# A change to a kernel

A Trainium2 kernel in raw Bass. Each change is traced through the code before it is run; then its result is given, and at the end why.

## The inputs

From the reference program:

~~~python
kernel_name = 'mk_decoder_postln_d1_seqx_r8_446aa3'
~~~

The reference program's inputs, by name, type and shape:

~~~text
x: float32 [8, 256, 128]
ctx_1024: float32 [8, 512, 128]
mask_BxS2_bk0: bool [8, 512]
L0_attn_q_proj_weight: float32 [128, 128]
L0_attn_k_proj_weight: float32 [128, 128]
L0_attn_v_proj_weight: float32 [128, 128]
L0_attn_o_proj_weight: float32 [128, 128]
L0_xattn_g1: float32 [128]
L0_xattn_b1: float32 [128]
L0_xattn_g2: float32 [128]
L0_xattn_b2: float32 [128]
L0_xattn_Wq: float32 [128, 1024]
L0_xattn_Wkv: float32 [128, 2048]
L0_xattn_Wout: float32 [1024, 128]
L0_ffn_w_router: float32 [128, 8]
L0_ffn_w1: float32 [8, 128, 256]
L0_ffn_w3: float32 [8, 128, 256]
L0_ffn_w2: float32 [8, 256, 128]
L0_ffn_sw1: float32 [128, 256]
L0_ffn_sw3: float32 [128, 256]
L0_ffn_sw2: float32 [256, 128]
~~~

## The kernel

This version passes the check below. Parts that the changes do not touch are left out, as marked.

~~~python
from contextlib import ExitStack
import concourse.bass as bass
from concourse import mybir
ALU = mybir.AluOpType
ACT = mybir.ActivationFunctionType
AX = mybir.AxisListType
F32 = mybir.dt.float32
F32R = mybir.dt.float32r
U8 = mybir.dt.uint8
U32 = mybir.dt.uint32
P = 128
BANK = 512
SLOTS = 3
O_BANK = 2 * SLOTS
# ... lines 15 to 18 left out
class Order:
    def __init__(self, batches, units, starts, beyond=()):
        self.batches, self.beyond = batches, beyond
        due = []
        for kind, (count, first, *step) in starts.items():
            for i in range(count):
                at = first + i * (step[0] if step else units / count)
                due.append((at % units, kind, int(-(at // units)), i))
        due.sort(key=lambda d: d[0])
        self.times = [d[0] for d in due]
        self.steps = [d[1:] for d in due]
        assert all(-1 <= rel <= 1 for _, rel, _ in self.steps)
    def has(self, kind, batch):
        return 0 <= batch < self.batches + (kind in self.beyond)
    def run(self, emit, between=None, done=(), left=()):
        between = between or {}
        for w in range(-1, self.batches + 1):
            inserted = sorted(between.get(w, ()), key=lambda x: x[0])
            for at, (kind, rel, i) in zip(self.times, self.steps):
                while inserted and inserted[0][0] <= at:
                    inserted.pop(0)[1]()
                b = w + rel
                if self.has(kind, b) and not (w == -1 and kind in done) and (kind, b) not in left and (kind, b, i) not in left:
                    emit(kind, b, b % 2, i)
            for _, insert in inserted:
                insert()
class Turns:
    def __init__(self, order, kinds, places, shift=0):
        self.order, self.places, self.shift = order, places, shift
        self.mine = [s for s in order.steps if s[0] in kinds]
        assert len(self.mine) % places == 0
        self.at = {(kind, i): n for n, (kind, _, i) in enumerate(self.mine)}
    def place(self, kind, i):
        return (self.at[kind, i] + self.shift) % self.places
    def before(self, kind, batch, i):
        while True:
            n = self.at[kind, i]
            rel = self.mine[n][1]
            kind, rel2, i = self.mine[n - self.places]
            batch = batch + (rel2 - rel - (n < self.places))
            if self.order.has(kind, batch):
                return kind, batch, i
            if batch < -2:
                return None
def hold(dve, place):
    dve.memset(place, 0.0)
def wait(engine, semaphore, count):
    if not isinstance(count, int) or count > 0:
        engine.wait_ge(semaphore, count)
def decoder_layer(nc, x, ctx, mask, wq, wk, wv, wo, g1, b1, g2, b2, xwq, xwkv, xwout,
                  w_router, w1, w3, w2, sw1, sw3, sw2, out):
    B, S, D = x.shape
    C = ctx.shape[1]
    T = S // P
    CT = C // P
    KT = CT + T
    KEYS = C + S
    SH = 16
    SD = D // SH
    SG = 4
    XH = 16
    XD = xwq.shape[1] // XH
    PAIRS = XH // 2
    INNER = XH * XD
    E, _, HID = w1.shape
    HB = HID // P
    NE = E + 1
    assert D == P and XD == 64 and SD == 8 and S == 2 * P and HB == 2
    top = ExitStack()
    def sem(name):
        return top.enter_context(nc.semaphore(name))
    def sb(stack, name, shape, dt=F32):
        return stack.enter_context(nc.sbuf_tensor(name, shape, dt))
    with top:
        ps = top.enter_context(nc.psum_tensor("ps", [P, 8, BANK], F32))
        def slot(s, n=2 * BANK, at=0):
            return ps[:, 2 * s:2 * s + 2, :].rearrange("p a b -> p (a b)")[:, at:at + n]
        ident = sb(top, "ident", [P, P])
        ones = sb(top, "ones", [P, S])
        state = sb(top, "state", [P, B * T, D])
# ... lines 99 to 114 left out
        m.xwkv, m.xwout, m.w_router, m.w1, m.w3, m.w2 = xwkv, xwout, w_router, w1, w3, w2
        m.sw1, m.sw3, m.sw2, m.B, m.S, m.D = sw1, sw3, sw2, B, S, D
        m.T, m.C, m.CT, m.KT, m.KEYS, m.SH = T, C, CT, KT, KEYS, SH
        m.SD, m.SG, m.XH, m.XD, m.PAIRS, m.INNER = SD, SG, XH, XD, PAIRS, INNER
        m.E, m.NE, m.HID, m.HB, m.ident, m.ones = E, NE, HID, HB, ident, ones
        m.state, m.stats, m.gb, m.w_rt = state, stats, gb, w_rt
        m.keep_all, m.wk_hi, m.wk_lo, m.wv_hi, m.wv_lo = keep_all, wk_hi, wk_lo, wv_hi, wv_lo
        m.wq_hi, m.wq_lo, m.wout = wq_hi, wq_lo, wout
        m.loaded_up, m.loaded_rest_up, m.loaded_down = sem("loaded_up"), sem("loaded_rest_up"), sem("loaded_down")
        m.out = out
        m.loaded_rest, m.loaded_ctx = sem("loaded_rest"), sem("loaded_ctx")
# ... lines 126 to 132 stand in the diff
        r = between_stages(nc, sem, sb, top, m)
        c = cross_attention(nc, sem, sb, ps, slot, m, r, x_mem, early, a.last_use)
        x_mem.close()
        e_mem = ExitStack()
        e = experts(nc, sem, sb, ps, slot, m, r, c, e_mem)
        def steps(emit, kind, count, at, apart):
            return [(at + i * apart, lambda i=i: emit(kind, 0, 0, i)) for i in range(count)]
        last = B - 1
        ahead = [("H", 0, i) for i in range(r.AHEAD)]
        with nc.Block() as block:
# ... lines 143 to 149 left out
            def _(pool):
                emit, more = c.gpsimd(pool), e.gpsimd(pool)
                a.gpsimd(pool, {last: steps(emit, "N1", 5, 0, 1) + steps(emit, "N2", 5, 9, 1),
# ... lines 153 to 198 stand in the diff
    B, S, T, D, E, NE, HID, HB = m.B, m.S, m.T, m.D, m.E, m.NE, m.HID, m.HB
    r.FIRST, r.AHEAD = 3, 2
    r.BEFORE_EXP, r.STEPS = 12, 18
    r.xt = sb(mem, "xt", [P, 2, S])
# ... lines 203 to 207 left out
    tiles = B * T
    r.logits = sb(mem, "logits", [P, tiles, E])
    r.index = sb(mem, "index", [P, tiles, E])
    r.best = sb(mem, "best", [P, 2, tiles])
    r.first = sb(mem, "first", [P, tiles])
    r.chosen = sb(mem, "chosen", [P, 2, tiles, E])
# ... lines 214 to 220 stand in the diff
    r.xt_copied, r.xh_done, r.x_ready = sem("r_xt_copied"), sem("r_xh_done"), sem("r_x_ready")
    r.logits_out = sem("r_logits_out")
    return r
def self_attention(nc, sem, sb, ps, m, mem):
    B, S, D, T, C, CT, KT = m.B, m.S, m.D, m.T, m.C, m.CT, m.KT
    SH, SD, SG, INNER = m.SH, m.SD, m.SG, m.INNER
    ident, state, gb = m.ident, m.state, m.gb
# ... lines 228 to 232 left out
    RING = 8
# ... lines 234 to 242 left out
        sb(mem, n, [P, SG, 4, 32], F32R) for n in ("aq_hi", "aq_lo", "ak_hi", "ak_lo"))
# ... lines 244 to 251 left out
    k_parts = sb(mem, "k_parts", [P, SG, S], F32R)
    q_parts = sb(mem, "q_parts", [P, 2, S], F32R)
    q_head = sb(mem, "q_head", [P, 4, S], F32R)
    vals = sb(mem, "vals", [P, 2, T, SH, 32])
# ... lines 256 to 273 left out
    full = {k: sem(f"a_{k}_full") for k in ("T", "K", "Q", "V", "S", "PT", "R", "OUT")}
# ... lines 275 to 286 left out
    heads_ready = sem("a_heads_ready")
    def taken(kind, batch, i):
        if kind == "PT":
            return (pt_dve if i % 2 else pt_act), batch * (SH // 2) + i // 2 + 1
        semaphore, per, steps = {
            "T": (x_ready, 1, 1), "K": (k_ready, SG, 1), "Q": (q_ready, SG, 1), "V": (v_ready, T, 1),
            "S": (masked_ready, SH * T, T), "R": (rsum_t_ready, SG, 1), "OUT": (added, 1, 1)}[kind]
        return semaphore, batch * per + (i + 1) * steps
# ... lines 295 to 297 left out
    dve_order = Order(B, SH, {
        "S": (SH, -0.5), "K": (SG, -3.5), "Q": (SG, -4.25), "PT": (SH // 2, 5.5),
        "XLO": (1, -5.25), "RECIP": (SG, 5.75), "NORM": (SG, 10), "OUT": (1, 23.5),
        "V": (T, -4.5)})
    act_order = Order(B, SH, {
        "EXP": (SH, 3), "PT": (SH // 2, 6.75), "K": (SG, -1.75), "Q": (SG, -3), "R": (SG, 11.25),
        "T": (1, -3.5)})
    pool_order = Order(B, SH, {
        "Q_HEAD": (SH, 1.25), "WIDE": (SG, 10.75), "SPLIT": (3, 6.5)})
# ... lines 307 to 329 left out
    def gpsimd(pool, between=None):
# ... lines 331 to 339 left out
        def emit(kind, b, par, i):
            if kind == "Q_HEAD":
                g = i // HG
                pool.wait_ge(q_ready, b * SG + g + 1)
                wait(pool, full["S"], b * SH + i - 3)
                pool.tensor_tensor(q_head[:, i % 4, :], q_parts[:, g % 2, :].bitcast(F32),
                                   head_of[:, i % HG:i % HG + 1].broadcast_to([P, S]),
                                   ALU.mult).then_inc(q_head_ready, 1)
            if kind == "SPLIT":
                hi, lo, whole, at = splits[i]
                cols, src = bass.ds(b * P, P), whole[:, bass.ds(b * P + at, P)]
                pool.wait_ge(loaded_kv, 32)
                pool.tensor_copy(hi[:, cols], src).then_inc(cross_hi, 1)
                pool.wait_ge(cross_hi, b * 3 + i + 1)
                pool.tensor_tensor(lo[:, cols], src, hi[:, cols].bitcast(F32), ALU.subtract).then_inc(cross_lo, 1)
            if kind == "WIDE":
                n = b * SG + i
                wait(pool, full["R"], n - 1)
                pool.wait_ge(rsum_ready, n + 1)
                src = rsum[:, i % 2, :, :].rearrange("p t h -> p (t h)").unsqueeze(2)
                pool.tensor_tensor(rsum_wide[:, i % 2, :, :, :].rearrange("p t h c -> p (t h) c"),
                                   m.ones[:, :].rearrange("p (a c) -> p a c", c=32),
                                   src.broadcast_to([P, T * HG, 32]), ALU.mult).then_inc(wide_ready, 1)
        pool_order.run(emit, between)
    def scalar(act, between=None):
# ... lines 365 to 367 left out
        nc.scalar.activation(wide_of(aq_hi), bank(0), ACT.Copy, scale=-SCALE).then_inc(wt_hi_done, 1)
# ... lines 369 to 402 left out
    def vector(dve, between=None):
# ... lines 404 to 411 left out
        for rows, col in ((slice(32, 64), 0), (slice(96, 128), 0), (slice(64, 96), 1), (slice(96, 128), 1)):
# ... lines 413 to 434 left out
                dve.tensor_tensor(xt_lo[:, par, :], bank(banks.place("T", 0), S),
                                  xt_hi[:, par, :].bitcast(F32), ALU.subtract).then_inc(x_ready, 1)
# ... lines 437 to 486 left out
    def tensor(pe, between=None):
# ... lines 488 to 567 left out
    def last_use(n):
        _, _, kind, i = max((-rel, at, k, i) for at, (k, rel, i) in enumerate(banks.mine) if banks.place(k, i) == n)
        return taken(kind, B - 1, i)
    a = Shared()
    a.sync, a.gpsimd, a.scalar, a.vector, a.tensor, a.last_use = sync, gpsimd, scalar, vector, tensor, last_use
    return a
# ... lines 574 to 587 stand in the diff
    e.vals = sb(mem, "xvals", [P, 2, KT, 4 * XD])
    e.k_parts = sb(mem, "xk_parts", [P, 2, 2, KEYS], F32R)
    e.q_parts = sb(mem, "xq_parts", [P, 2, 2, 2, S], F32R)
    return e
def cross_attention(nc, sem, sb, ps, slot, m, r, mem, early, last_use):
    B, S, D, T, C, CT, KT, KEYS = m.B, m.S, m.D, m.T, m.C, m.CT, m.KT, m.KEYS
    XH, XD, PAIRS = m.XH, m.XD, m.PAIRS
    ident, state, stats, gb, E = m.ident, m.state, m.stats, m.gb, m.E
    UNITS = XH * T
    Q_SCALE = -float(XD) ** -0.5
    ctx_in, bar, normed, y, k_raw, y_hi, y_lo = (
        early.ctx_in, early.bar, early.normed, early.y, early.k_raw, early.y_hi, early.y_lo)
    vals, k_parts, q_parts, moments = early.vals, early.k_parts, early.q_parts, early.moments
# ... lines 601 to 614 left out
    powers = sem("x_powers")
# ... lines 616 to 618 left out
    full = {k: sem(f"x_{k}_full") for k in ("TC", "TX", "K", "Q", "V", "S", "PT", "R", "OUT")}
    yc_ready, yx_ready = sem("x_yc_ready"), sem("x_yx_ready")
    yh_done, y_split = sem("x_yh_done"), sem("x_y_split")
# ... lines 622 to 633 left out
    heads_ready = sem("x_heads_ready")
    added = sem("x_added")
    def taken(kind, batch, i):
        if kind == "PT":
            return (pt_dve if i % 2 else pt_act), batch * (UNITS // 2) + i // 2 + 1
        if kind == "Q":
            return q_lo_done, batch * XH + 2 * i + 2
        if kind == "TX" and batch >= 2:
            return r.xt_copied, batch - 1
        if kind == "TC" and batch >= 2:
            return r.logits_out, batch - 1
        semaphore, per = {
            "TC": (yc_ready, 1), "TX": (yx_ready, 1), "K": (k_out, PAIRS), "V": (v_ready, PAIRS),
            "S": (masked_ready, UNITS), "R": (rsum_t_ready, PAIRS), "OUT": (added, 1)}[kind]
        return semaphore, batch * per + i + 1
# ... lines 649 to 652 left out
    dve_order = Order(B, UNITS, {
        "S": (UNITS, -1.75), "Q": (PAIRS, -6), "HI": (XH, -4), "RECIP": (PAIRS, 2.5),
        "NORM": (PAIRS, 9.25), "PT": (UNITS // 2, 2.25), "OUT": (1, 38.5), "NORMED": (KT, -17.5, 0.5),
        "BAR": (1, -26), "Y": (1, -11), "TWICE": (XH, -5),
        "STATS": (KT, -32, 0.75), "NORM1": (2, -23.5, 0.75),
        "NORM2": (1, 47), "XHI": (1, 51), "LOGITS": (1, 52)})
    act_order = Order(B, UNITS, {
        "K": (PAIRS, -5), "Q": (PAIRS, -6.75), "V": (PAIRS, -3.25), "R": (PAIRS, 5.5),
        "PT": (UNITS // 2, 1.25), "EXP": (UNITS, -1), "TC": (1, -12.5), "TX": (1, -14)}, beyond=("TX",))
    pool_order = Order(B, UNITS, {
        "LO": (XH, -5.5), "WIDE": (PAIRS, 2.75), "Y": (1, -13), "N1": (5, -30.5, 1), "N2": (5, -24.5, 1),
        "N3": (5, 40, 1), "XLO": (1, 53)})
    slots = Turns(pe_order, full, SLOTS, 1)
# ... lines 666 to 671 left out
            semaphore, per = {"LO": (k_ready, XH), "Y": (y_split, 1), "WIDE": (wide_ready, PAIRS),
                              "XLO": (r.x_ready, 1)}[kind]
# ... lines 674 to 747 left out
    def scalar(act):
        def emit(kind, b, par, i):
            if kind in ("TC", "TX") and b < B:
                act.wait_ge(m.loaded_rest, 16 * 7)
                act.wait_ge(full[kind], b + 1)
                wait(act, y_split, b)
# ... lines 754 to 759 stand in the diff
                wait(act, r.logits_out, b - 3)
                nc.scalar.activation(r.xt[:, par, :], slot(slots.place("TX", 0), S, BANK), ACT.Copy
                                     ).then_inc(r.xt_copied, 1)
            if kind == "K":
                act.wait_ge(full["K"], b * PAIRS + i + 1)
                wait(act, k_ready, b * XH + 2 * i)
                nc.scalar.activation(k_raw[:, :], slot(slots.place("K", i), KEYS), ACT.Copy).then_inc(k_out, 1)
            if kind == "Q":
                act.wait_ge(full["Q"], b * PAIRS + i + 1)
                wait(act, full["S"], b * UNITS + 4 * (i - 1))
                for h in range(2):
                    rows = slice(h * XD, (h + 1) * XD)
# ... lines 772 to 799 left out
    def vector(dve):
        def emit(kind, b, par, i):
# ... lines 802 to 871 left out
                dve.tensor_tensor_reduce(masked[:, i % 4, :], slot(slots.place("S", i), KEYS), bar[:, par, :], 1.0, 3e38,
                                         ALU.add, ALU.min, low[:, i % 4:i % 4 + 1]).then_inc(masked_ready, 1)
# ... lines 874 to 901 left out
            if kind == "NORM2":
                dve.wait_ge(r.scaled, b + 1)
                for j in range(T):
                    tokens = state[:, b * T + j, :]
# ... lines 906 to 917 left out
    def tensor(pe):
        wk_hi, wk_lo, wv_hi, wv_lo = m.wk_hi, m.wk_lo, m.wv_hi, m.wv_lo
        def emit(kind, b, par, i):
            if kind in full:
                s = slots.place(kind, i)
                earlier = slots.before(kind, b, i)
                if earlier:
                    wait(pe, *taken(*earlier))
                    if earlier[0] == "TC":
                        pe.wait_ge(yc_ready, min(earlier[1] + 1, B))
                else:
                    for n in (2 * s, 2 * s + 1):
                        pe.wait_ge(*last_use(n))
            if kind in ("TC", "TX") and b < B:
# ... lines 932 to 937 stand in the diff
                    last = nc.tensor.transpose(slot(s, P, BANK + j * P), state[:, (b - 2) * T + j, :], ident[:, :])
            if kind == "TC" and b >= 2:
                pe.wait_ge(r.xt_copied, b - 1)
# ... lines 941 to 948 left out
            if kind == "K":
                pe.wait_ge(y_split, b + 1)
                wh, wl = (a[:, i * P:(i + 1) * P] for a in (wk_hi, wk_lo))
# ... lines 952 to 957 left out
            if kind == "Q":
                pe.wait_ge(y_split, b + 1)
                wh, wl = (a[:, i * P:(i + 1) * P] for a in (m.wq_hi, m.wq_lo))
# ... lines 961 to 1022 left out
    def sync(sp):
# ... lines 1024 to 1029 left out
        for b in range(2, B):
            sp.wait_ge(normed_ready, KT * (b - 1))
            sp.wait_ge(m.loaded_ctx, 16 * b)
            sp.dma_start(ctx_in[:, b % 2, :, :], ctx_rows[b]).then_inc(m.loaded_ctx, 16)
    c = Shared()
    c.first_contexts = first_contexts
    c.sync, c.gpsimd, c.scalar, c.vector, c.tensor = sync, gpsimd, scalar, vector, tensor
    c.pe_order, c.dve_order, c.act_order, c.pool_order = pe_order, dve_order, act_order, pool_order
# ... lines 1038 to 1043 stand in the diff
        b, _, _, kind, i = max(uses, key=lambda u: (u[0] - u[1], u[2]))
        return taken(kind, b, i)
    c.last_user = last_user
    return c
def experts(nc, sem, sb, ps, slot, m, r, c, mem):
    B, S, D, T, E, NE, HID, HB = m.B, m.S, m.D, m.T, m.E, m.NE, m.HID, m.HB
# ... lines 1050 to 1103 stand in the diff
            if kind == "UP":
                whole, hi, lo, e = up(i)
                if i == 0:
                    for n in range(E):
# ... lines 1108 to 1119 stand in the diff
                pool.wait_ge(measured, b + 1)
                wait(pool, normalized, b)
                pool.tensor_tensor(n_gap[:, :], me, mo, ALU.subtract)
                pool.tensor_tensor(n_var[:, :], ve, vo, ALU.add)
                pool.tensor_tensor(n_sum[:, :], me, mo, ALU.add).then_inc(link, 1)
# ... lines 1125 to 1127 left out
                pool.tensor_scalar(n_mean[:, :], n_sum[:, :], 0.5, None, ALU.mult).then_inc(link, 1)
                pool.wait_ge(link, b * LINKS + 2)
                pool.tensor_tensor(n_var[:, :], n_var[:, :], n_fix[:, :], ALU.add).then_inc(link, 1)
# ... lines 1131 to 1133 left out
                pool.tensor_tensor(n_fix[:, :], n_root[:, :], n_root[:, :], ALU.mult).then_inc(link, 1)
                pool.wait_ge(link, b * LINKS + 5)
                pool.tensor_tensor(n_fix[:, :], n_fix[:, :], n_var[:, :], ALU.mult).then_inc(link, 1)
                pool.wait_ge(link, b * LINKS + 6)
                pool.tensor_tensor(n_fix[:, :], three, n_fix[:, :], ALU.subtract).then_inc(link, 1)
# ... lines 1139 to 1145 stand in the diff
                whole, hi, lo, e = up(i)
# ... lines 1147 to 1180 stand in the diff
            def wide(a):
                return a.unsqueeze(2).broadcast_to([P, count, E])
# ... lines 1183 to 1204 left out
            if n == 14:
                last = dve.tensor_tensor(gate[:, 1, tiles], gate[:, 0, tiles], gap[:, tiles], ALU.mult)
            if n in (15, 16):
# ... lines 1208 to 1230 stand in the diff
                    tokens = state[:, b * T + j, :]
# ... lines 1232 to 1264 stand in the diff
            if kind == "XT":
# ... lines 1266 to 1287 stand in the diff
                    for k in range(HB):
                        o = slot(s, S, part * BANK + k * S)
                        wh, wl = (a[:, part, e, k * P:(k + 1) * P] for a in (hi, lo))
# ... lines 1291 to 1311 stand in the diff
          "L0_xattn_b2", "L0_xattn_Wq", "L0_xattn_Wkv", "L0_xattn_Wout", "L0_ffn_w_router", "L0_ffn_w1",
          "L0_ffn_w3", "L0_ffn_w2", "L0_ffn_sw1", "L0_ffn_sw3", "L0_ffn_sw2"]
# ... lines 1314 to 1328 left out
~~~

## The check

Each version is built for the chip and then run in the instruction-level simulator with its race detector on. The run must end, and the outputs must be finite and agree with the reference within bounds. A version can fail by a data race, a semaphore race, a deadlock, NaN or inf, wrong values, a read of memory that it has not written, or a refusal by the build. The simulator fills memory that was never written with NaN and refuses most reads of bytes that still belong to an earlier tile. The race detector takes semaphore waits and drains, with what follows from them, as order. Queue order serves between TensorE's matmuls and transposes, except in the row-tile case below; on another engine it does not order a compute instruction's write after an earlier compute instruction's read, whatever the distance. It also counts as data races, when nothing orders them, two engines on one PSUM bank and 32-partition quadrant, reads included; two matmuls from different row tiles of one tiling mode into one bank and quadrant; and two Pool instructions in which different Q7 cores both read or both write the same 16 partitions, the cores being counted from each operand's start partition. A wait on an engine's compute instruction covers its earlier compute instructions. Most reads of SBUF or PSUM bytes last written under another tensor's name are refused, padding included.

## Change 1, to the kernel above

~~~diff
--- before.py
+++ after.py
@@ -126,7 +126,8 @@
         m.cross_hi, m.cross_lo = sem("cross_hi"), sem("cross_lo")
         m.self_added = sem("self_added")
         early = cross_early(cross, sb, m)
-        m.room, m.powers = early.vals, early.powers
+        m.room, m.powers, m.front = early.vals, early.powers, early.front
+        m.hidden_hi, m.hidden_lo, m.wide_room = early.y_hi, early.y_lo, (early.k_parts, early.q_parts)
         a_mem, x_mem = ExitStack(), ExitStack()
         a = self_attention(nc, sem, sb, ps, m, a_mem)
         a_mem.close()
@@ -153,46 +154,53 @@
                                 B: steps(emit, "Y", 1, 9, 1)})
                 c.pool_order.run(emit, {1: steps(more, "UP", r.FIRST, 3, 2)}, done=("N1", "N2", "Y"),
                                  left=[("N3", last), ("XLO", last)])
-                for at in range(r.FIRST, r.FIRST + 2):
-                    more("UP", 0, 0, at)
-                for at in range(5):
-                    emit("N3", last, last % 2, at)
-                for at in range(r.FIRST + 2, NE):
-                    more("UP", 0, 0, at)
-                more("XLO", last, last % 2, 0)
-                e.tail_order.run(more)
+                e.pool_order.run(more, between={
+                    0: [(at, lambda i=i: more("UP", 0, 0, i)) for i, at in ((3, 0.1), (5, 0.2), (7, 4.2))]
+                    + [(2.5 + 0.01 * i, lambda i=i: emit("N3", last, last % 2, i)) for i in range(5)]
+                    + [(7.5, lambda: more("XLO", last, last % 2, 0))]})
             @block.scalar
             def _(act):
                 emit, more = c.scalar(act), e.scalar(act)
                 a.scalar(act, {B: steps(emit, "TX", 1, 5, 1) + steps(emit, "TC", 1, 5, 1)})
-                c.act_order.run(emit, {1: steps(more, "UP", r.FIRST, 2, 2), last: steps(more, "EXP", 1, 27, 1), B: steps(more, "H", r.AHEAD, 5, 1)},
-                                done=("TX", "TC"))
-                for at in range(r.FIRST, NE):
-                    more("UP", 0, 0, at)
-                e.order.run(more, left=ahead, between={0: [(5.5, lambda: more("XT", last, last % 2, 0))], 1: [(0.5, lambda: more("EXP", 1, 0, 0))]})
+                c.act_order.run(emit, {1: steps(more, "UP", r.FIRST, 2, 2), last - 1: steps(more, "EXP", 1, 29, 1),
+                                       B: steps(more, "H", r.AHEAD, 5, 1)}, done=("TX", "TC"))
+                for i in range(3):
+                    more("DOWN", 0, 0, i)
+                    more("UP", 0, 0, r.FIRST + i)
+                e.act_order.run(more, left=ahead, between={
+                    0: [(2.2 + 0.5 * (i - 3), lambda i=i: more("DOWN", 0, 0, i)) for i in range(3, NE)]
+                    + [(3.1 + 0.5 * (i - 6), lambda i=i: more("UP", 0, 0, i)) for i in range(6, NE)]
+                    + [(6.75, lambda: more("XT", last, last % 2, 0))],
+                    1: [(0.5, lambda: more("EXP", 1, 0, 0))],
+                    2: [(7.75, lambda: more("GATES", 0, 0, 0))]})
             @block.vector
             def _(dve):
                 emit, more = c.vector(dve), e.vector(dve)
                 a.vector(dve, {B - 2: steps(emit, "STATS", KT, 0, 2),
                                last: steps(emit, "NORM1", 2, 4, 1) + steps(emit, "NORMED", KT, 13, 0.5),
                                B: steps(emit, "BAR", 1, 3, 1) + steps(emit, "Y", 1, 7, 1)})
-                c.dve_order.run(emit, {last: steps(more, "ROUTE", r.BEFORE_EXP, 20.5, 0.5)
-                                      + [(28.5 + 0.3 * n, lambda n=r.BEFORE_EXP + n: more("ROUTE", 0, 0, n))
-                                         for n in range(r.STEPS - r.BEFORE_EXP)],
-                                       B: steps(more, "H", r.AHEAD, 5.5, 0.25)},
+                c.dve_order.run(emit, {last - 1: steps(more, "ROUTE", r.BEFORE_EXP, 21, 0.5),
+                                       last: [(1 + 0.4 * n, lambda n=r.BEFORE_EXP + n: more("ROUTE", 0, 0, n))
+                                              for n in range(r.STEPS - r.BEFORE_EXP)],
+                                       B: steps(more, "H", 1, 5.5, 0.25)},
                                 done=("STATS", "NORM1", "NORMED", "BAR", "Y"), left=[("NORM2", last), ("XHI", last), ("LOGITS", last)])
-                e.dve_order.run(more, left=ahead, between={0: [(4.25, lambda: emit("NORM2", last, last % 2, 0)),
-                                           (5.75, lambda: more("XHI", last, last % 2, 0)),
-                                           (6.75, lambda: more("LOGITS", last, last % 2, 0))]
-                                       + [(7 + 0.17 * n, lambda n=n: more("ROUTE", 1, 0, n)) for n in range(r.BEFORE_EXP)],
-                                       1: [(2 + 0.3 * n, lambda n=r.BEFORE_EXP + n: more("ROUTE", 1, 0, n))
-                                           for n in range(r.STEPS - r.BEFORE_EXP)]})
+                e.dve_order.run(more, left=ahead[:1], between={
+                    0: [(0.5 + 0.5 * i, lambda i=i: more("DOWN", 0, 0, i)) for i in range(NE)]
+                    + [(at, lambda i=i: more("UP", 0, 0, i)) for i, at in ((4, 1.2), (6, 3.2), (8, 5.2))]
+                    + [(4.25, lambda: emit("NORM2", last, last % 2, 0)),
+                       (7.25, lambda: more("XHI", last, last % 2, 0)),
+                       (8.25, lambda: more("LOGITS", last, last % 2, 0))]
+                    + [(8.4 + 0.04 * n, lambda n=n: more("ROUTE", 1, 0, n)) for n in range(r.BEFORE_EXP)],
+                    1: [(2 + 0.3 * n, lambda n=r.BEFORE_EXP + n: more("ROUTE", 1, 0, n))
+                        for n in range(r.STEPS - r.BEFORE_EXP)]})
             @block.tensor
             def _(pe):
                 emit, more = c.tensor(pe), e.tensor(pe)
                 a.tensor(pe, {B: steps(emit, "TX", 1, 4, 1) + steps(emit, "TC", 1, 4, 1)})
                 c.pe_order.run(emit, {B: steps(more, "H", r.AHEAD, 2, 1)}, done=("TX", "TC"))
-                e.order.run(more, left=ahead, between={0: [(5, lambda: more("XT", last, last % 2, 0)), (6, lambda: more("LOGITS", last, last % 2, 0))]})
+                e.order.run(more, left=ahead, between={
+                    0: [(6.5, lambda: more("XT", last, last % 2, 0)), (8, lambda: more("LOGITS", last, last % 2, 0))],
+                    2: [(7, lambda: more("GATES", 0, 0, 0))]})
         e_mem.close()
 def between_stages(nc, sem, sb, mem, m):
     r = Shared()
@@ -214,7 +222,11 @@
     r.scratch = sb(mem, "scratch", [P, tiles, E])
     r.gap = sb(mem, "gap", [P, tiles])
     r.gate = sb(mem, "gate", [P, 2, tiles])
-    r.gates = sb(mem, "gates", [P, tiles, E])
+    r.gates = sb(mem, "gates", [P, B, E, T])
+    r.gates_t = sb(mem, "gates_t", [P, 2, P])
+    r.gate_rows = nc.dram_tensor("gate_rows", [B * E * T, P], F32, kind="Internal").ap()
+    r.EARLY = 6
+    r.chain, r.gates_out = sem("r_chain"), sem("r_gates_out")
     r.moments = [sb(mem, "r_" + n, [P, T]) for n in ("gap", "total", "var", "fix", "mean", "root")]
     r.measured, r.renormed = sem("r_measured"), sem("r_renormed")
     r.link, r.scaled = sem("r_link"), sem("r_scaled")
@@ -574,14 +586,16 @@
 def cross_early(mem, sb, m):
     e = Shared()
     T, CT, KT, KEYS, D, S, XD = m.T, m.CT, m.KT, m.KEYS, m.D, m.S, m.XD
-    e.ctx_in = sb(mem, "ctx_in", [P, 2, CT, D])
+    front = sb(mem, "front", [P, 2 * CT * D + KT * D + KEYS])
+    e.front = front
+    e.ctx_in = front[:, 0:2 * CT * D].rearrange("p (a c d) -> p a c d", a=2, c=CT)
     e.stats = sb(mem, "xstats", [P, KT, 6])
     e.moments = [sb(mem, "x_" + n, [P, KT]) for n in ("gap", "total", "var", "fix", "mean", "root")]
     e.powers = sb(mem, "x_powers", [P, 2, KT])
     e.spare = sb(mem, "x_spare", [P, 1])
     e.bar = sb(mem, "bar", [P, 2, KEYS])
-    e.normed = sb(mem, "normed", [P, KT, D])
-    e.y = sb(mem, "y", [P, KEYS])
+    e.normed = front[:, 2 * CT * D:2 * CT * D + KT * D].rearrange("p (c d) -> p c d", c=KT)
+    e.y = front[:, 2 * CT * D + KT * D:2 * CT * D + KT * D + KEYS]
     e.k_raw = sb(mem, "k_raw", [P, KEYS])
     e.y_hi = sb(mem, "y_hi", [P, 2, KEYS], F32R)
     e.y_lo = sb(mem, "y_lo", [P, 2, KEYS], F32R)
@@ -754,6 +768,11 @@
                 lo, hi, g, ready = {"TC": (0, C, 0, yc_ready), "TX": (C, KEYS, 2, yx_ready)}[kind]
                 nc.scalar.activation(y[:, lo:hi], slot(slots.place(kind, 0), hi - lo), ACT.Identity,
                                      scale=gb[:, g:g + 1], bias=gb[:, g + 1:g + 2]).then_inc(ready, 1)
+            if kind == "TX" and b == B:
+                act.wait_ge(full["TX"], b + 1)
+                rows = r.EARLY * E * T
+                nc.scalar.activation(r.gates_t[0:rows, 0, :], slot(slots.place("TX", 0), P)[0:rows, :], ACT.Copy
+                                     ).then_inc(r.gates_out, 1)
             if kind == "TX" and b >= 2:
                 act.wait_ge(full["TX"], b + 1)
                 wait(act, r.x_ready, b - 3)
@@ -932,6 +951,10 @@
                 pe.wait_ge(normed_ready, KT * (b + 1))
                 for n, j in enumerate(range(CT) if kind == "TC" else range(CT, KT)):
                     last = nc.tensor.transpose(slot(s, P, n * P), normed[:, j, :], ident[:, :])
+            if kind == "TX" and b == B:
+                pe.wait_ge(r.chain, r.STEPS)
+                nc.tensor.transpose(slot(s, P)[0:r.EARLY * E * T, :],
+                                    r.gates[:, 0:r.EARLY, :, :].rearrange("p b e t -> p (b e t)"), ident[:, :])
             if kind == "TX" and b >= 2:
                 pe.wait_ge(r.renormed, b - 1)
                 for j in range(T):
@@ -1038,6 +1061,7 @@
     c.free = slots.place("OUT", 0) + 2
     c.transposed, c.summed, c.done = (full["PT"], B * UNITS), (pv_done, B * PAIRS), (added, B)
     c.heads_ready = heads_ready, B * PAIRS
+    c.scored, c.split, c.copied = (full["S"], B * UNITS), (y_split, B), (yx_ready, B)
     def last_user(s):
         uses = [(B - 1 + (k in pe_order.beyond), rel, at, k, i) for at, (k, rel, i) in enumerate(slots.mine)
                 if slots.place(k, i) == s]
@@ -1050,54 +1074,89 @@
     ident, state, FIRST = m.ident, m.state, r.FIRST
     logits, index, best, first, chosen, scratch, gap, gate, gates = (
         r.logits, r.index, r.best, r.first, r.chosen, r.scratch, r.gap, r.gate, r.gates)
-    silu, hidden = (m.room[:, a, :, :].rearrange("p k c -> p (k c)").rearrange("p (n c) -> p n c", n=3) for a in range(2))
+    RING = 3
+    def ring(a):
+        return a.rearrange("p k c -> p (k c)").rearrange("p (n c) -> p n c", n=RING)
+    silu, hidden = (ring(m.room[:, a, :, :]) for a in range(2))
+    hidden_hi, hidden_lo = ring(m.hidden_hi[:, :, :]), ring(m.hidden_lo[:, :, :])
+    w_down = m.front[:, 0:NE * HB * D].rearrange("p (e k d) -> p e k d", e=NE, k=HB)
+    wide = [m.wide_room[0][:, :, :, :].rearrange("p a h k -> p (a h k)"),
+            m.wide_room[1][:, :, :, :, :].rearrange("p a h n s -> p (a h n s)")]
+    wide = [a.bitcast(F32)[:, 0:E * S].rearrange("p (e s) -> p e s", e=E) for a in wide]
     w_rest = sb(mem, "w_rest", [P, 2, NE - FIRST, HID])
-    w_down = sb(mem, "w_down", [P, NE, HB, D])
     rest_hi = sb(mem, "rest_hi", [P, 2, NE - FIRST, HID], F32R)
     rest_lo = sb(mem, "rest_lo", [P, 2, NE - FIRST, HID], F32R)
+    down_hi = sb(mem, "down_hi", [P, NE, HB, D], F32R)
+    down_lo = sb(mem, "down_lo", [P, NE, HB, D], F32R)
+    summed_t = sb(mem, "summed_t", [P, 2, S])
     n_stats = sb(mem, "n_stats", [P, T, 6])
     n_spare = sb(mem, "n_spare", [P, 1])
     n_gap, n_sum, n_mean, n_var, n_root, n_fix = (
         sb(mem, "n_" + n, [P, T]) for n in ("gap", "sum", "mean", "var", "root", "fix"))
     index_ready = sem("e_index_ready")
-    up_hi_done, up_ready = sem("e_up_hi_done"), sem("e_up_ready")
-    xt_full, logits_full = sem("e_xt_full"), sem("e_logits_full")
-    chain = sem("e_chain")
+    up_hi_done, up_ready, up_ready_dve = sem("e_up_hi_done"), sem("e_up_ready"), sem("e_up_ready_dve")
+    down_hi_done, down_ready = sem("e_down_hi_done"), sem("e_down_ready")
+    xt_full, logits_full, gates_full = sem("e_xt_full"), sem("e_logits_full"), sem("e_gates_full")
+    gates_out, rows_written, loaded_wide = sem("e_gates_out"), sem("e_rows_written"), sem("e_loaded_wide")
     exp_gap = sem("e_exp_gap")
-    full = {k: sem(f"e_{k}_full") for k in ("H", "Y")}
-    silu_done = sem("e_silu_done")
+    h_full, y_full, back_full = sem("e_h_full"), sem("e_y_full"), sem("e_back_full")
+    silu_done, weighted = sem("e_silu_done"), sem("e_weighted")
     hidden_ready = sem("e_hidden_ready")
-    summed = sem("e_summed")
+    hi_done, split = sem("e_hi_done"), sem("e_split")
+    sum_out, summed = sem("e_sum_out"), sem("e_summed")
     measured = sem("e_measured")
     link = sem("e_link")
     scaled = sem("e_scaled")
     normalized = sem("e_normalized")
     stored = sem("e_stored")
     LINKS = 7
-    def taken(kind, batch, i):
-        if kind == "H":
-            return hidden_ready, batch * NE + i + 1
-        return summed, (batch * NE + i + 1) * T
-    LAG = 2
-    order = Order(B, NE, {"H": (NE, 0), "Y": (NE, LAG)})
-    dve_order = Order(B, NE, {"H": (NE, 0), "Y": (NE, LAG), "NORM": (1, NE + LAG + 2.25)})
-    tail_order = Order(B, NE, {"TAIL": (1, NE + LAG + 2.5)})
-    slots = Turns(order, full, SLOTS, c.free)
+    LAG = 3
+    END = NE + LAG
+    order = Order(B, NE, {"H": (NE, 0), "Y": (NE, LAG), "BACK": (1, END + 1.5)})
+    dve_order = Order(B, NE, {"H": (NE, 0), "LO": (NE, 1.75), "ADD": (1, END + 1.9), "NORM": (1, END + 4.5)})
+    act_order = Order(B, NE, {"H": (NE, 0), "HI": (NE, 1.5), "SUM": (1, END + 0.6)})
+    pool_order = Order(B, NE, {"GATE": (NE, 0.75), "TAIL": (1, END + 2.5)})
+    slots = Turns(order, ("H",), SLOTS, c.free)
     def up(e):
         return (r.w_up, r.up_hi, r.up_lo, e) if e < FIRST else (w_rest, rest_hi, rest_lo, e - FIRST)
+    def lo_of(e):
+        if e >= FIRST and e % 2 == 0:
+            return up_ready_dve, (e - FIRST + 1) // 2
+        return up_ready, e + 1 if e < FIRST else FIRST + (e - FIRST) // 2 + 1
     def loads(sp):
+        sp.wait_ge(*c.split)
+        sp.dma_start(w_down[:, 0, :, :], m.sw2.rearrange("(k p) d -> p k d", p=P)).then_inc(m.loaded_down, 16)
+        sp.dma_start(w_down[:, 1:NE, :, :].rearrange("p e k d -> p (e k) d"),
+                     m.w2.rearrange("e (k p) d -> p (e k) d", p=P)).then_inc(m.loaded_down, 16)
+        rows = r.EARLY * E * T
+        sp.wait_ge(r.gates_out, 1)
+        sp.dma_start(r.gate_rows[0:rows, :], r.gates_t[0:rows, 0, :]).then_inc(rows_written, 16)
+        load_wide(sp, 0)
         sp.wait_ge(*c.transposed)
         for n, routed in enumerate((m.w1, m.w3)):
             sp.dma_start(w_rest[:, n, :, :], routed[FIRST - 1:E].rearrange("e d h -> d e h")).then_inc(m.loaded_rest_up, 16)
-        sp.dma_start(w_down[:, 0, :, :], m.sw2.rearrange("(k p) d -> p k d", p=P)).then_inc(m.loaded_down, 16)
-        sp.dma_start(w_down[:, 1:NE, :, :].rearrange("p e k d -> p (e k) d"),
-                     m.w2.rearrange("e (k p) d -> p (e k) d", p=P)).then_inc(m.loaded_down, 16)
+        load_wide(sp, 1)
+    def load_wide(sp, b):
+        sp.wait_ge(rows_written, 16 if b < r.EARLY else 32)
+        if b < 2:
+            sp.wait_ge(*c.scored)
+        else:
+            sp.wait_ge(weighted, E * (b - 1))
+        wait(sp, loaded_wide, 16 * b)
+        n = E * T
+        sp.dma_start(wide[b % 2], r.gate_rows[b * n:(b + 1) * n, :].rearrange("(e t) p -> e (t p)", e=E).partition_broadcast(P)
+                     ).then_inc(loaded_wide, 16)
     def stores(sp):
         rows_out = m.out.rearrange("b (j p) d -> b p j d", p=P)
-        def emit(kind, b, par, i):
+        for b in range(B):
+            if b + 2 == r.EARLY:
+                rows = r.EARLY * E * T
+                sp.wait_ge(gates_out, 1)
+                sp.dma_start(r.gate_rows[rows:B * E * T, :], r.gates_t[0:B * E * T - rows, 1, :]).then_inc(rows_written, 16)
+            if b + 2 < B:
+                load_wide(sp, b + 2)
             sp.wait_ge(normalized, b + 1)
             sp.dma_start(rows_out[b], state[:, b * T:(b + 1) * T, :]).then_inc(stored, 16)
-        tail_order.run(emit)
         sp.wait_ge(stored, 16 * B)
     def gpsimd(pool):
         def emit(kind, b, par, i):
@@ -1108,12 +1167,21 @@
                         last = pool.memset(index[:, :, n:n + 1], float(n - E))
                     last.then_inc(index_ready, 1)
                 pool.wait_ge(up_hi_done, i + 1)
+                if i >= FIRST:
+                    pool.wait_ge(*c.summed)
                 pool.tensor_tensor(lo[:, :, e, :], whole[:, :, e, :], hi[:, :, e, :].bitcast(F32),
                                    ALU.subtract).then_inc(up_ready, 1)
             if kind == "XLO":
                 pool.wait_ge(r.xh_done, b + 1)
                 pool.tensor_tensor(r.xt_lo[:, b, :], r.xt[:, par, :], r.xt_hi[:, b, :].bitcast(F32),
                                    ALU.subtract).then_inc(r.x_ready, 1)
+            if kind == "GATE" and i > 0:
+                n = b * NE + i
+                pool.wait_ge(silu_done, n + 1)
+                pool.wait_ge(loaded_wide, 16 * (b + 1))
+                values = silu[:, i % RING, :].rearrange("p (k s) -> p k s", k=HB)
+                pool.tensor_tensor(values, values, wide[par][:, i - 1:i, :].broadcast_to([P, HB, S]), ALU.mult
+                                   ).then_inc(weighted, 1)
             if kind == "TAIL":
                 me, ve, mo, vo = (n_stats[:, :, i] for i in (1, 2, 4, 5))
                 half, three = m.powers[:, 0, 0:T], m.powers[:, 1, 0:T]
@@ -1139,7 +1207,7 @@
                 pool.wait_ge(link, b * LINKS + 7)
                 pool.tensor_tensor(n_root[:, :], n_root[:, :], n_fix[:, :], ALU.mult).then_inc(scaled, 1)
         return emit
-    groups = ((0, (B - 1) * T), ((B - 1) * T, B * T))
+    groups = ((0, r.EARLY * T), (r.EARLY * T, B * T))
     def scalar(act):
         def emit(kind, b, par, i):
             if kind == "UP":
@@ -1147,34 +1215,51 @@
                 act.wait_ge(m.loaded_up, 64)
                 if i >= FIRST:
                     act.wait_ge(m.loaded_rest_up, 32)
-                    act.wait_ge(*c.summed)
+                    act.wait_ge(*c.transposed)
                 nc.scalar.activation(hi[:, :, e, :], whole[:, :, e, :], ACT.Copy).then_inc(up_hi_done, 1)
+            if kind == "DOWN":
+                act.wait_ge(m.loaded_down, 32)
+                act.wait_ge(*c.summed)
+                nc.scalar.activation(down_hi[:, i, :, :], w_down[:, i, :, :], ACT.Copy).then_inc(down_hi_done, 1)
             if kind == "XT":
                 act.wait_ge(xt_full, 1)
                 act.wait_ge(r.x_ready, b - 1)
                 act.wait_ge(r.logits_out, b - 1)
-                nc.scalar.activation(r.xt[:, par, :], ps[:, O_BANK, 0:S], ACT.Copy).then_inc(r.xt_copied, 1)
+                nc.scalar.activation(r.xt[:, par, :], ps[:, O_BANK + 1, 0:S], ACT.Copy).then_inc(r.xt_copied, 1)
             if kind == "EXP":
                 lo, hi = groups[b]
-                act.wait_ge(chain, b * r.STEPS + r.BEFORE_EXP)
+                act.wait_ge(r.chain, b * r.STEPS + r.BEFORE_EXP)
                 nc.scalar.activation(gap[:, lo:hi], gap[:, lo:hi], ACT.Exp).then_inc(exp_gap, 1)
+            if kind == "GATES":
+                rows = (B - r.EARLY) * E * T
+                act.wait_ge(gates_full, 1)
+                nc.scalar.activation(r.gates_t[0:rows, 1, :], ps[0:rows, O_BANK + 1, 0:P], ACT.Copy).then_inc(gates_out, 1)
             if kind == "H":
                 n, s = b * NE + i, slots.place(kind, i)
                 act.wait_ge(*c.summed)
-                act.wait_ge(full["H"], n + 1)
-                wait(act, hidden_ready, n - 2)
-                nc.scalar.activation(silu[:, i % 3, :],
+                act.wait_ge(h_full, n + 1)
+                wait(act, hidden_ready, n - RING + 1)
+                nc.scalar.activation(silu[:, i % RING, :],
                                      slot(s, HB * S), ACT.Silu).then_inc(silu_done, 1)
+            if kind == "HI":
+                n = b * NE + i
+                act.wait_ge(hidden_ready, n + 1)
+                wait(act, y_full, n - RING + 1)
+                nc.scalar.activation(hidden_hi[:, i % RING, :], hidden[:, i % RING, :], ACT.Copy).then_inc(hi_done, 1)
+            if kind == "SUM":
+                act.wait_ge(y_full, (b + 1) * NE)
+                wait(act, back_full, b - 1)
+                nc.scalar.activation(summed_t[:, par, :], ps[:, O_BANK + par, 0:S], ACT.Copy).then_inc(sum_out, 1)
         return emit
     def vector(dve):
         def route(g, n):
             tiles = slice(*groups[g])
             count = groups[g][1] - groups[g][0]
             if n == 0:
-                dve.wait_ge(r.logits_out, (B - 1, B)[g])
+                dve.wait_ge(r.logits_out, (r.EARLY, B)[g])
                 dve.wait_ge(index_ready, 1)
             else:
-                dve.wait_ge(chain, g * r.STEPS + n)
+                dve.wait_ge(r.chain, g * r.STEPS + n)
             if n == r.BEFORE_EXP:
                 dve.wait_ge(exp_gap, g + 1)
             values, numbers, work = logits[:, tiles, :], index[:, tiles, :], scratch[:, tiles, :]
@@ -1208,23 +1293,57 @@
                 pick = chosen[:, n - 15, tiles, :]
                 last = dve.tensor_tensor(pick, pick, wide(gate[:, n - 15, tiles]), ALU.mult)
             if n == 17:
-                last = dve.tensor_tensor(gates[:, tiles, :], chosen[:, 0, tiles, :], chosen[:, 1, tiles, :], ALU.add)
-            last.then_inc(chain, 1)
+                first_b, end_b = (n // T for n in groups[g])
+                one, two = (chosen[:, k, tiles, :].rearrange("p (b t) e -> p b e t", t=T) for k in range(2))
+                last = dve.tensor_tensor(gates[:, first_b:end_b, :, :], one, two, ALU.add)
+            last.then_inc(r.chain, 1)
         def emit(kind, b, par, i):
             if kind == "ROUTE":
                 route(b, i)
-                return
             if kind == "XHI":
                 dve.wait_ge(r.xt_copied, b + 1)
                 dve.tensor_copy(r.xt_hi[:, b, :], r.xt[:, par, :]).then_inc(r.xh_done, 1)
-                return
             if kind == "LOGITS":
                 dve.wait_ge(logits_full, 1)
                 dve.tensor_copy(logits[:, b * T:(b + 1) * T, :],
                                 ps[:, O_BANK + 1, 0:T * E].rearrange("p (t e) -> p t e", t=T)).then_inc(r.logits_out, 1)
-                return
-            if kind == "Y" and i == NE - 1:
+            if kind == "UP":
+                whole, hi, lo, e = up(i)
+                dve.wait_ge(up_hi_done, i + 1)
+                dve.wait_ge(*c.summed)
+                dve.tensor_tensor(lo[:, :, e, :], whole[:, :, e, :], hi[:, :, e, :].bitcast(F32),
+                                  ALU.subtract).then_inc(up_ready_dve, 1)
+            if kind == "DOWN":
+                dve.wait_ge(down_hi_done, i + 1)
+                dve.wait_ge(*c.done)
+                dve.tensor_tensor(down_lo[:, i, :, :], w_down[:, i, :, :], down_hi[:, i, :, :].bitcast(F32),
+                                  ALU.subtract).then_inc(down_ready, 1)
+            if kind == "H":
+                n, s = b * NE + i, slots.place(kind, i)
+                dve.wait_ge(silu_done, n + 1)
+                if i > 0:
+                    dve.wait_ge(weighted, b * E + i)
+                wait(dve, hi_done, n - RING + 1)
+                dve.tensor_tensor(hidden[:, i % RING, :], slot(s, HB * S, BANK),
+                                  silu[:, i % RING, :], ALU.mult).then_inc(hidden_ready, 1)
+            if kind == "LO":
+                n = b * NE + i
+                dve.wait_ge(hi_done, n + 1)
+                wait(dve, y_full, n - RING + 1)
+                dve.tensor_tensor(hidden_lo[:, i % RING, :], hidden[:, i % RING, :],
+                                  hidden_hi[:, i % RING, :].bitcast(F32), ALU.subtract).then_inc(split, 1)
+            if kind == "ADD":
+                tokens = state[:, b * T:(b + 1) * T, :]
+                dve.wait_ge(r.renormed, b + 1)
+                dve.wait_ge(back_full, b + 1)
                 wait(dve, scaled, b)
+                dve.tensor_tensor(tokens, ps[:, O_BANK + par, S:S + T * D].rearrange("p (t d) -> p t d", t=T), tokens,
+                                  ALU.add).then_inc(summed, 1)
+                dve.wait_ge(summed, b + 1)
+                dve.memset(n_spare[:, :], 0.0)
+                for j in range(T):
+                    last = dve.bn_stats(n_stats[:, j:j + 1, :], state[:, bass.ds(b * T + j, 1), :])
+                last.then_inc(measured, 1)
             if kind == "NORM":
                 dve.wait_ge(scaled, b + 1)
                 for j in range(T):
@@ -1232,33 +1351,6 @@
                     last = dve.tensor_scalar(tokens, tokens, n_mean[:, j:j + 1], n_root[:, j:j + 1],
                                              ALU.subtract, ALU.mult)
                 last.then_inc(normalized, 1)
-                return
-            n, s = b * NE + i, slots.place(kind, i)
-            if kind == "H":
-                dve.wait_ge(silu_done, n + 1)
-                wait(dve, full["Y"], n - 2)
-                dve.tensor_tensor(hidden[:, i % 3, :], slot(s, HB * S, BANK),
-                                  silu[:, i % 3, :], ALU.mult).then_inc(hidden_ready, 1)
-            if kind == "Y":
-                dve.wait_ge(full["Y"], n + 1)
-                if i == 0:
-                    dve.wait_ge(r.renormed, b + 1)
-                if i == 1:
-                    dve.wait_ge(chain, r.STEPS * (1 if b < B - 1 else 2))
-                for j in range(T):
-                    tokens, y = state[:, b * T + j, :], slot(s, D, j * D)
-                    wait(dve, summed, n * T + j - 1)
-                    if i == 0:
-                        dve.tensor_tensor(tokens, y, tokens, ALU.add).then_inc(summed, 1)
-                    else:
-                        dve.scalar_tensor_tensor(out=tokens, in0=y, scalar=gates[:, b * T + j, i - 1:i], in1=tokens,
-                                                 op0=ALU.mult, op1=ALU.add).then_inc(summed, 1)
-                if i == NE - 1:
-                    dve.wait_ge(summed, (n + 1) * T)
-                    dve.memset(n_spare[:, :], 0.0)
-                    for j in range(T):
-                        last = dve.bn_stats(n_stats[:, j:j + 1, :], state[:, bass.ds(b * T + j, 1), :])
-                    last.then_inc(measured, 1)
         return emit
     def tensor(pe):
         def emit(kind, b, par, i):
@@ -1266,22 +1358,29 @@
                 pe.wait_ge(r.renormed, b + 1)
                 pe.wait_ge(*c.heads_ready)
                 for j in range(T):
-                    last = nc.tensor.transpose(ps[:, O_BANK, j * P:(j + 1) * P], state[:, b * T + j, :], ident[:, :])
+                    last = nc.tensor.transpose(ps[:, O_BANK + 1, j * P:(j + 1) * P], state[:, b * T + j, :], ident[:, :])
                 last.then_inc(xt_full, 1)
-                return
             if kind == "LOGITS":
                 pe.wait_ge(r.xt_copied, b + 1)
                 for j in range(T):
                     last = nc.tensor.matmul(ps[:, O_BANK + 1, j * E:(j + 1) * E], r.xt[:, par, j * P:(j + 1) * P],
                                             m.w_rt[:, :], start=True, stop=True)
                 last.then_inc(logits_full, 1)
-                return
-            n, s = b * NE + i, slots.place(kind, i)
-            earlier = slots.before(kind, b, i)
-            wait(pe, *(taken(*earlier) if earlier else c.last_user(s)))
+            if kind == "GATES":
+                pe.wait_ge(r.chain, 2 * r.STEPS)
+                pe.wait_ge(summed, 2)
+                nc.tensor.transpose(ps[0:(B - r.EARLY) * E * T, O_BANK + 1, 0:P],
+                                    gates[:, r.EARLY:B, :, :].rearrange("p b e t -> p (b e t)"), ident[:, :]
+                                    ).then_inc(gates_full, 1)
             if kind == "H":
+                n, s = b * NE + i, slots.place(kind, i)
+                earlier = slots.before(kind, b, i)
+                if earlier:
+                    pe.wait_ge(hidden_ready, earlier[1] * NE + earlier[2] + 1)
+                else:
+                    pe.wait_ge(*c.last_user(s))
                 pe.wait_ge(r.x_ready, b + 1)
-                pe.wait_ge(up_ready, i + 1)
+                pe.wait_ge(*lo_of(i))
                 _, hi, lo, e = up(i)
                 xh, xl = r.xt_hi[:, b, :], r.xt_lo[:, b, :]
                 for part in range(2):
@@ -1291,21 +1390,37 @@
                         nc.tensor.matmul(o, wh, xh, start=True, stop=False)
                         nc.tensor.matmul(o, wh, xl, start=False, stop=False)
                         last = nc.tensor.matmul(o, wl, xh, start=False, stop=True)
-                last.then_inc(full["H"], 1)
+                last.then_inc(h_full, 1)
             if kind == "Y":
-                pe.wait_ge(m.loaded_down, 32)
-                pe.wait_ge(hidden_ready, n + 1)
-                for j in range(T):
-                    for k in range(HB):
-                        last = nc.tensor.matmul(slot(s, D, j * D),
-                                                hidden[:, i % 3, k * S + j * P:k * S + (j + 1) * P],
-                                                w_down[:, i, k, :], start=(k == 0), stop=(k == HB - 1))
-                last.then_inc(full["Y"], 1)
+                n = b * NE + i
+                pe.wait_ge(down_ready, i + 1)
+                pe.wait_ge(split, n + 1)
+                if i == 0:
+                    pe.wait_ge(*c.heads_ready)
+                    wait(pe, summed, b - 1)
+                    if b == 1:
+                        pe.wait_ge(r.logits_out, B)
+                    if b == 3:
+                        pe.wait_ge(gates_out, 1)
+                o = ps[:, O_BANK + par, 0:S]
+                for k in range(HB):
+                    wh, wl = (a[:, i, k, :] for a in (down_hi, down_lo))
+                    xh, xl = (a[:, i % RING, k * S:(k + 1) * S] for a in (hidden_hi, hidden_lo))
+                    nc.tensor.matmul(o, wh, xh, start=(i == 0 and k == 0), stop=False)
+                    nc.tensor.matmul(o, wh, xl, start=False, stop=False)
+                    last = nc.tensor.matmul(o, wl, xh, start=False, stop=(i == NE - 1 and k == HB - 1))
+                last.then_inc(y_full, 1)
+            if kind == "BACK":
+                pe.wait_ge(sum_out, b + 1)
+                for j in range(T):
+                    last = nc.tensor.transpose(ps[:, O_BANK + par, S + j * D:S + (j + 1) * D],
+                                               summed_t[:, par, j * P:(j + 1) * P], ident[:, :])
+                last.then_inc(back_full, 1)
         return emit
     e = Shared()
     e.loads, e.stores = loads, stores
     e.gpsimd, e.scalar, e.vector, e.tensor = gpsimd, scalar, vector, tensor
-    e.order, e.dve_order, e.tail_order = order, dve_order, tail_order
+    e.order, e.dve_order, e.act_order, e.pool_order = order, dve_order, act_order, pool_order
     return e
 INPUTS = ["x", "ctx_1024", "mask_BxS2_bk0", "L0_attn_q_proj_weight", "L0_attn_k_proj_weight",
           "L0_attn_v_proj_weight", "L0_attn_o_proj_weight", "L0_xattn_g1", "L0_xattn_b1", "L0_xattn_g2",
~~~

### Trace

1. Hunks in order.
- Setup: `m.front`, `m.hidden_hi/lo` (from `y_hi`, `y_lo`), `m.wide_room` (from `k_parts`, `q_parts`).
- Block: the Pool, ScalarE, VectorE and TensorE schedules of the expert stage; the first `r.BEFORE_EXP` ROUTE steps and EXP of group 0 move one window earlier.
- `between_stages`: `gates` becomes [P, B, E, T]; new `gates_t`, DRAM `gate_rows`, `r.chain`, `r.gates_out`, `EARLY = 6`.
- `cross_early`: `ctx_in`, `normed`, `y` become views of `front`.
- Cross attention: TX of batch B also transposes the early gates.
- Experts: gates are multiplied into `silu` on Pool; `hidden` is split into hi and lo; the down product accumulates in bank 6 or 7; SUM, BACK and ADD return it to `state`; new semaphores throughout.

2. Sizes. The passing `silu` view cuts KT·256 columns into three parts indexed as HB·S = 512, so KT = 6, C = 512, KEYS = 768. `front` has 1024 + 768 + 768 = 2560 columns. The inserted expert numbers and FIRST = 3 fit NE = 9, E = 8. Then `w_down` takes 9·2·128 = 2304 columns, which fits. `y_hi` has 1536 = 3·512 columns. `k_parts` has 3072 and `q_parts` 2048, against E·S = 2048. The views are legal, and each keeps the name of its tensor.

3. Is `front` overwritten too early? `sp.wait_ge(*c.split)` waits for `y_split` = B. `y` is copied from a slot that transposes of `normed` filled, and `normed` comes from `ctx_in`; the split of `y` follows. That chain closes the new DMA into `front`.

4. Gate rows. TX of batch B waits `r.chain, r.STEPS`, so group 0 is written to `gates`. Taking B = 8, 6·8·2 = 96 columns become 96 partitions of the slot's first bank, while the state transposes use its second. ScalarE waits `full["TX"]`, copies 96 rows and increments `gates_out`. LOGITS sits at 52 of 32 units, so batch 5 is emitted in window 6 at 20; ROUTE starts there at 21 with `logits_out` 6. EXP is at 29 and the remaining steps come at 1 to 3 of window 7, so no cycle appears.

5. Wide loads. `rows_written` reaches 16 and is waited on before the second row DMA is issued; later batches wait 32. `wait(sp, loaded_wide, 16 * b)` leaves one wide load in flight, so its counts are unambiguous, as the Trainium skill's DMA page (Bandwidth & Descriptors) requires for a shared semaphore. The first two loads wait for all S matmuls, the last readers of `k_parts` and `q_parts`. Later ones wait `weighted, E * (b - 1)`, which is every GATE of batch b−2.

6. PSUM. Y of batch b uses bank 6 + par. SUM waits all nine Y, BACK waits `sum_out`, ADD waits `back_full`, and Y of b+2 waits `summed`. Bank 7 first serves XT and LOGITS; Y of batch 1 waits `logits_out, B`. GATES waits `summed, 2`, and Y of batch 3 waits `gates_out`. One start per bank opens the Y group. These close.

7. Ring `silu`, three places. ScalarE H n waits `hidden_ready` ≥ n−2, so VectorE H n−3 is done, and that waited on its GATE. Closed. `hidden_hi`: HI n waits `y_full` ≥ n−2, so Y n−3 is done, which waited `split` ≥ n−2, so LO n−3 has read. Closed. `hidden_lo` closes on the same `y_full`.

8. Ring `hidden`. Its readers are now HI on ScalarE and LO on VectorE: `dve.tensor_tensor(hidden_lo[:, i % RING, :], hidden[:, i % RING, :], ...)`. The writer is H on VectorE, whose only wait for reuse is `wait(dve, hi_done, n - RING + 1)`. That count covers HI n−3. What covers LO n−3?

9. VectorE positions: H n at n, LO n−3 at n−1.25, H n−1 at n−1, LO n−2 at n−0.25, H n at n. The read and the later write share one engine, and the check says queue order there does not order a write after an earlier read. A semaphore path must therefore lead from LO n−3, or from a VectorE instruction after it, back to a wait before H n.

10. Paths into H n:
- `silu_done` n+1: ScalarE H n waits `h_full` n+1 and `hidden_ready` n−2. TensorE H n waits `hidden_ready` for n−3. In `order`, H n and Y n−3 both stand at n, and the stable sort puts H first; so only Y n−4 precedes it, with `split` n−3, which means LO n−4.
- `weighted`: GATE n waits `silu_done` and `loaded_wide`. Neither adds a VectorE instruction after LO n−3.
- `hi_done` from HI n−3, and through LO n−2 from HI n−2: the latter waits `hidden_ready` n−1, which means H n−2 at position n−2, before LO n−3 at n−1.25.
- `y_full` in LO n−2: at least n−4, so Y n−5.
The newest VectorE instruction known complete is H n−2. LO n−3 is after it.

11. Real numbers, batch 4, H 5 (n = 41, place 2). It overwrites `hidden[:, 2, :]`, read by LO 2 (n = 38). LO 2 increments `split` to 39. The first wait for `split` 39 is TensorE Y 2, queued behind TensorE H 5. VectorE H 5 waits `hi_done` 39, `silu_done` 42 and `weighted` 37; none needs `split` 39. In batch 4 no inserted ROUTE, UP or DOWN adds a wait. NORM and ADD of batch 3 stand at 7.5 and 4.9 of window 4 (END = 12, less 9). ADD at 4.9 waits `back_full` 4, whose TensorE BACK stands at 4.5, before H 5 and after Y 1 at 4. Y 1 waits `split` 38, so LO 1 is covered there and LO 2 still is not.

12. Could batch 0 hide it earlier? H 3 writes the place that LO 0 reads. DOWN inserts wait `down_hi_done`, from ScalarE, whose latest VectorE knowledge is `hidden_ready` 2, that is H 1. `c.done` is older. `lo_of(3)` gives Pool's `up_ready`. None covers LO 0 at 1.75, so the gap is already open at the first reuse.

13. Remaining places. `rest_hi` now waits `c.transposed` instead of `c.summed`; what cross attention kept at those bytes is in lines left out, so nothing is concluded. `tokens` in ADD is ordered by `renormed`; the stage statistics by `scaled`; TAIL by `measured` and `normalized`.

14. The Trainium skill's VectorE page says the pipeline drain is not a data-visibility fence, and no explicit drain stands between LO and H. The earlier code read `hidden` only on TensorE and had a `full["Y"]` wait for it; the new code replaced that with `hi_done`, which speaks for one of two readers. The write in H after the read in LO is unordered at every steady reuse, independent of timing. Nothing found earlier would stop the run sooner. The forecast is a data race on `hidden` between VectorE LO n−3 and VectorE H n.

Verdict before the run: it fails with a data race (chance of passing: 17 in 100).

### Result

The version deadlocked.

~~~text
DeadlockException: Deadlock detected!
simulate(): machine quiescent with 9 timeline(s) still parked — deadlock:
  Core 0: PE waits for DVE, DVE waits for PE.
  Core 0: PE is stuck at I-21629 (EventSemaphore, just before kernel.py:1390): x_added (Sem191) is 7 and must be >= 8. DVE I-11224 (TensorTensor, kernel.py:915) would add 1, but DVE is stuck at it.
  Core 0: DVE is stuck at I-11224 (TensorTensor, kernel.py:915): x_OUT_full (Sem170) is 7 and must be >= 8. PE I-21659 (Matmult, kernel.py:1037) would add 1, but comes 29 instructions after I-21629, where PE is stuck.
  Core 0: SP is stuck at I-128 (EventSemaphore, just before kernel.py:1147): e_weighted (Sem209) is 0 and must be >= 8. PL I-2103 (TensorTensor, kernel.py:1183) would add 1, but comes 5 instructions after I-2096, where PL is stuck; 63 more instructions would add to it.
  Core 0: ACT is stuck at I-5781 (Activation, kernel.py:1242): e_h_full (Sem205) is 1 and must be >= 2. PE I-21641 (Matmult, kernel.py:1392) would add 1, but comes 12 instructions after I-21629, where PE is stuck; 70 more instructions would add to it.
  Core 0: PL is stuck at I-2096 (EventSemaphore, just before kernel.py:1172): e_up_hi_done (Sem193) is 3 and must be >= 4. ACT I-5788 (Activation, kernel.py:1219) would add 1, but comes 4 instructions after I-5781, where ACT is stuck; 5 more instructions wo
~~~

## Trying a fix

PE waits for `x_added` 8 in expert H 1; VectorE's cross OUT waits for `x_OUT_full` 8, which PE issues later. Formerly `Turns` mixed H and Y: H 0, Y 7, H 1 gave places OUT+2 and OUT+1. With `("H",)` alone, H 1 gets OUT+3, which is OUT's place modulo 3, yet `r.AHEAD` issues it before OUT. The two early H need the other places: `c.free` must be OUT+1, moving no work.
The same slip recurs: Pool XLO (7.5) waits for VectorE XHI (7.25), behind H 7, which waits `weighted` 7 from GATE 7 (7.75), behind XLO. XLO must follow GATE 7. Separately, steps 8 to 11 hold: H also needs `split` before overwriting `hidden`.

~~~diff
--- before.py
+++ after.py
@@ -158,5 +158,5 @@
                     0: [(at, lambda i=i: more("UP", 0, 0, i)) for i, at in ((3, 0.1), (5, 0.2), (7, 4.2))]
                     + [(2.5 + 0.01 * i, lambda i=i: emit("N3", last, last % 2, i)) for i in range(5)]
-                    + [(7.5, lambda: more("XLO", last, last % 2, 0))]})
+                    + [(7.8, lambda: more("XLO", last, last % 2, 0))]})
             @block.scalar
             def _(act):
@@ -1059,5 +1059,5 @@
     c.sync, c.gpsimd, c.scalar, c.vector, c.tensor = sync, gpsimd, scalar, vector, tensor
     c.pe_order, c.dve_order, c.act_order, c.pool_order = pe_order, dve_order, act_order, pool_order
-    c.free = slots.place("OUT", 0) + 2
+    c.free = slots.place("OUT", 0) + 1
     c.transposed, c.summed, c.done = (full["PT"], B * UNITS), (pv_done, B * PAIRS), (added, B)
     c.heads_ready = heads_ready, B * PAIRS
@@ -1325,4 +1325,5 @@
                     dve.wait_ge(weighted, b * E + i)
                 wait(dve, hi_done, n - RING + 1)
+                wait(dve, split, n - RING + 1)
                 dve.tensor_tensor(hidden[:, i % RING, :], slot(s, HB * S, BANK),
                                   silu[:, i % RING, :], ALU.mult).then_inc(hidden_ready, 1)
~~~

H 0 and H 1 take OUT+1 and OUT+2; H 2 takes OUT's place after cross attention has been issued. GATE 7 then precedes XLO, so H 7 and XHI can proceed. H n waits for LO n−3, already ahead of it on VectorE, so that wait adds no cycle. The risk is the left-out `pe_order`: the last user of OUT+1 must be free one position earlier. Memory sizes stay unchanged; a further race in the new stage is possible. Chance of passing: 72 in 100.

The patched version passed the check.

The run confirms that with all three hunks together the deadlock is gone; it was not on a chip, and no hunk was tested alone. The patch cures the fault and keeps the change whole. The XLO cycle is read from the printed positions; no message reported it. The kept `hi_done` wait is redundant, as LO n−3 itself waits for HI n−3. "steps 8 to 11 hold" is false for step 11: ADD's `dve.wait_ge(summed, b + 1)` covers LO 2 before H 5. For the same reason the closing sentence of step 10 does not hold for every n. That OUT+1 is free one position earlier rested on left-out `pe_order`.

## Why change 1 failed

The code and message give the rule: a wait must not need an instruction queued behind it on its own engine. Y's turn between H 0 and H 1 protected the early H before. XLO had no GATE behind it then. A chip would hang too: the waits are in the program, and the Trainium skill's hang page (Debugging Trainium Hangs) lists unsatisfiable waits as a cause.

For `hidden`, the check's own rule decides: a reuse must be ordered after every reader, and VectorE's queue does not order its write after its earlier read. Formerly TensorE was the reader, and `full["Y"]` covered it. No run shows that a chip would meet this overwrite; the third hunk meets the check's rule.

The trace in hindsight. Step 6 covered only banks 6 and 7. No step computed the places of `slots = Turns(order, ("H",), SLOTS, c.free)`, though the shift was unchanged while the kinds shrank. Taking H 0 and H 1 modulo 3 and reading `c.last_user(s)` would have pointed to the clash, though TensorE's own position for OUT is in the left-out `pe_order` and only the message gives its place behind H 1; VectorE's OUT, at 38.5 of 32 units, falls at 6.5 of the window in which H 1 is inserted at 3.

Step 4's "no cycle appears" tested the gate chain only. Pool's XLO against GATE 7 was never compared, although all positions are printed. Step 14's "Nothing found earlier would stop the run sooner" was therefore unsupported.

The race of steps 8, 9 and 12 recounts correctly: `hi_done` covers HI n−3, not LO n−3. Step 10 holds for H 3 of batch 0 but not for every n: its list leaves out VectorE's waits on its own increments, and TAIL, which stands before GATE 5 on Pool and waits `measured`. Step 11's example is false: inside ADD of batch 3, at 4.9, VectorE waits `summed` 4, which its own instruction increments, and that covers its earlier LO 2 at 3.75 before H 5. H 6 is covered the same way through LO 3 at 4.75, so step 14's "at every steady reuse" is too wide; H 3 of batch 0 in step 12 has no such wait and stands. No run showed the race, as the deadlock came first. The patched version does not have it: `wait(dve, split, n - RING + 1)` covers LO n−3.

To carry over. When the kinds or the shift of a rotation of slots change, recompute the places of the instructions issued ahead and check that their first-use waits are not met by work queued behind them. Compare inserted positions across engines the same way when a new per-step wait such as `weighted` is added.
